# Recommendation-model scoring: embedding lookups, pairwise interactions and a three-layer MLP

A Trainium2 kernel in raw Bass, and a series of changes to it. Each change is traced through the code, then its result is given.

The kernel scores 512 samples in four tiles of 128 from dense features and 26 embedding tables. The 11 smallest tables are looked up on the PE as one-hot matmuls: ACT and DVE split each table into `high` and `low` parts and make the masks, and `s_used` counts the finished lookup steps. The other 15 tables are gathered row by row on the Pool queue into `emb` and transposed by the PE. A `Fori` loop on the PE then forms the 27 by 27 products of each tile in `prod`, transposes the selected pairs and runs the three layers (the last tile's third layer comes after the loop), while unrolled loops on DVE and ACT evacuate PSUM and pack the next tile into `xT`. Hand-placed semaphores such as `s_ready`, `s_prod`, `s_pair`, `s_l1` and `s_l2` order every handover of a buffer or PSUM bank between engines.

## The inputs

The reference program's inputs, by name, type and shape:

~~~text
r_dense_features: float32 [512, 128]
ids: int32 [512, 26]
tbl_0: float32 [12500, 128]
tbl_1: float32 [12500, 128]
tbl_2: float32 [1000, 128]
tbl_3: float32 [125000, 128]
tbl_4: float32 [1250, 128]
tbl_5: float32 [12500, 128]
tbl_6: float32 [1250, 128]
tbl_7: float32 [12500, 128]
tbl_8: float32 [1250, 128]
tbl_9: float32 [12500, 128]
tbl_10: float32 [1000, 128]
tbl_11: float32 [12500, 128]
tbl_12: float32 [1000, 128]
tbl_13: float32 [1000, 128]
tbl_14: float32 [1250, 128]
tbl_15: float32 [1000, 128]
tbl_16: float32 [1000, 128]
tbl_17: float32 [12500, 128]
tbl_18: float32 [1250, 128]
tbl_19: float32 [12500, 128]
tbl_20: float32 [1250, 128]
tbl_21: float32 [1250, 128]
tbl_22: float32 [1250, 128]
tbl_23: float32 [1250, 128]
tbl_24: float32 [1000, 128]
tbl_25: float32 [1000, 128]
W_top1: float32 [607, 512]
b_top1: float32 [512]
W_top2: float32 [512, 256]
b_top2: float32 [256]
W_top3: float32 [256, 1]
~~~

## The kernel

This version passes the check below.

~~~python
from contextlib import ExitStack
import numpy as np
import concourse.bass as bass
from concourse import mybir
F32 = mybir.dt.float32
F32R = mybir.dt.float32r
I16 = mybir.dt.int16
I32 = mybir.dt.int32
ALU = mybir.AluOpType
ACT = mybir.ActivationFunctionType
P = 128
BATCH = 512
D = 128
TABLES = 26
SLOTS = TABLES + 1
SLOT_PITCH = 32
HID1, HID2 = 512, 256
TILES = BATCH // P
RESIDENT = 11
GATHERED = TABLES - RESIDENT
FIRST_SLOT = 1 + RESIDENT
GROUPS = [(0, 4), (4, 4), (8, 4), (12, 3)]
NG = len(GROUPS)
T_BANKS = 3
PAIRS = [tuple(range(r, min(r + 2, RESIDENT))) for r in range(0, RESIDENT, 2)]
RAW_PAIRS = 3
SPLIT_PAIRS = 2
MASKS = 6
PIECE = 4
AHEAD = 3
ON_ACT = [0, 1, 1, 1, 1, 0]
QUADS = 4
MATMULS = P // QUADS
HALF = (SLOTS - 1) // 2
ROW_PITCH = 40
K_ROWS = 9
K_PAIRS = K_ROWS * HALF
K_TILES = SLOTS // K_ROWS
SPREAD = 2
WARM_UP, WARM_KEEP = 6, 10
B1, B2, W3, ROW_ID = 0, HID1 // P, HID1 // P + HID2 // P, HID1 // P + 2 * (HID2 // P)
W1D, W1P, W2, W_END = 0, 2 * HID1, (2 + K_TILES) * HID1, (2 + K_TILES) * HID1 + (HID1 // P) * HID2
def build(nc, dense_t, ids, spread_ids, pair_ids, other_ids, resident, gathered, weights, out):
    n_rows = [a.shape[1] // (len(p) * D) for a, p in zip(resident, PAIRS) for _ in p]
    kinds = sorted(set(n_rows))
    row_id = {n: ROW_ID + sum(kinds[:i]) for i, n in enumerate(kinds)}
    most = max(n_rows)
    first_step = [sum(n_rows[p[0]] for p in PAIRS[:b]) for b in range(len(PAIRS) + 1)]
    pieces = n_rows[0] // PIECE
    assert n_rows[0] == n_rows[1] == pieces * PIECE
    def made_on_dve(b, k):
        return first_step[b] + k + 1 - sum(ON_ACT[:b + 1])
    with ExitStack() as ctx:
        def sb(name, shape, dt=F32):
            return ctx.enter_context(nc.sbuf_tensor(name, shape, dt))
        def sem(name):
            return ctx.enter_context(nc.semaphore(name))
        ids_sb = sb("ids_sb", [P, ids.shape[1]], I32)
        col_sb = ids_sb[:, TILES * GATHERED:].bitcast(F32)
        emb = sb("emb", [P, 2 * GATHERED, D])
        ident = sb("ident", [P, P])
        table = sb("table", [P, RAW_PAIRS, 2 * most * D])
        high = sb("high", [P, SPLIT_PAIRS, 2 * most * D], F32R)
        low = sb("low", [P, SPLIT_PAIRS, 2 * most * D], F32R)
        ids_h = sb("ids_h", [P, RESIDENT, BATCH], I16)
        id_rows = sb("id_rows", [SPREAD, BATCH], I16)
        id_exact = sb("id_exact", [SPREAD, BATCH], F32R)
        row_of = sb("row_of", [SPREAD, SPREAD, P], F32R)
        mask = sb("mask", [P, MASKS, 2, BATCH], F32R)
        apart = sb("apart", [P, 2, BATCH], I16)
        known = sb("known", [D, 1 + RESIDENT, BATCH])
        xT = sb("xT", [D, MATMULS, QUADS, SLOT_PITCH])
        inter_s = sb("inter_s", [P, SLOTS * (ROW_PITCH + 1) + 1])
        pairs_s = sb("pairs_s", [P, K_TILES, K_PAIRS])
        pairs = sb("pairs", [P, K_TILES, P])
        w_sb = sb("w_sb", [P, W_END])
        w1_sum = sb("w1_sum", [P, HID1])
        h1 = sb("h1", [P, HID1 // P, P])
        h2 = sb("h2", [P, HID2 // P, P])
        table_load = sb("table_load", [1, 2])
        y_row = sb("y_row", [1, BATCH])
        prod = ctx.enter_context(nc.psum_tensor("prod", [P, MATMULS, SLOT_PITCH], F32))
        half_bank = [prod[:, h * MATMULS // 2:(h + 1) * MATMULS // 2, :].rearrange("p j g -> p (j g)")
                     for h in range(2)]
        bank = [ctx.enter_context(nc.psum_tensor(f"bank{i}", [P, 512], F32)) for i in range(6)]
        l1_bank = [bank[0], bank[1]]
        pt_bank = [bank[2], half_bank[0], half_bank[1]]
        l2_bank = bank[2]
        y_bank = bank[2]
        t_bank = [bank[3], bank[4], bank[5]]
        id_bank = l1_bank
        look_banks = [l1_bank, half_bank] * 3
        s_ids = sem("s_ids")
        s_warm = sem("s_warm")
        s_spread_ids = sem("s_spread_ids")
        s_pair_ids = sem("s_pair_ids")
        s_other_ids = sem("s_other_ids")
        s_id_exact = sem("s_id_exact")
        s_spread = sem("s_spread")
        s_ids_h = sem("s_ids_h")
        s_ids_h_dve = sem("s_ids_h_dve")
        s_piece = [sem(f"s_piece{i}") for i in range(2 * pieces)]
        s_table = {b: sem(f"s_table{b}") for b in range(1, len(PAIRS))}
        s_dense = sem("s_dense")
        s_w = sem("s_w")
        s_gather = [[sem(f"s_gather{i}_{g}") for g in range(NG)] for i in range(2)]
        s_first = sem("s_first")
        s_zero = sem("s_zero")
        s_ident = sem("s_ident")
        s_w1sum = sem("s_w1sum")
        s_mask = sem("s_mask")
        s_apart = sem("s_apart")
        s_mask_act = sem("s_mask_act")
        s_used = sem("s_used")
        s_high_piece = sem("s_high_piece")
        s_low_piece = sem("s_low_piece")
        s_high = sem("s_high")
        s_low = sem("s_low")
        s_known = sem("s_known")
        s_ready = sem("s_ready")
        s_kept_last = sem("s_kept_last")
        s_tr = sem("s_tr")
        s_pack = [sem(f"s_pack{g}") for g in range(NG)]
        s_prod = sem("s_prod")
        s_blk = sem("s_blk")
        s_wrap = sem("s_wrap")
        s_pick = [sem(f"s_pick{k}") for k in range(K_TILES)]
        s_ptr = sem("s_ptr")
        s_pair = [sem(f"s_pair{k}") for k in range(K_TILES)]
        s_l1 = sem("s_l1")
        s_h1_act = sem("s_h1_act")
        s_h1_dve = sem("s_h1_dve")
        s_l2 = sem("s_l2")
        s_h2 = sem("s_h2")
        s_l3 = sem("s_l3")
        s_y = sem("s_y")
        s_out = sem("s_out")
        blocks = inter_s[:, 0:SLOTS * ROW_PITCH].rearrange("s (g f) -> s g f", f=ROW_PITCH)
        def part_of(part, slots, r):
            n = n_rows[r] * D
            return part[:, r // 2 % slots, r % 2 * n:(r % 2 + 1) * n]
        def raw(r):
            return part_of(table, RAW_PAIRS, r)
        def split(part, r):
            return part_of(part, SPLIT_PAIRS, r)
        def piece(part, i):
            n = PIECE * D
            return part(i % 2)[:, i // 2 * n:(i // 2 + 1) * n]
        def raw_piece(i):
            n = PIECE * D
            first = (i % 2 * n_rows[0] + i // 2 * PIECE) * D
            return resident[0][:, first:first + n]
        warm = high[:, 1, 0:P].bitcast(F32)
        def looked(r):
            return look_banks[r // 2][r % 2][:, 0:BATCH]
        def made(step):
            return mask[:, step % MASKS, :, :]
        def partners(k):
            first = (ROW_PITCH + 1) * K_ROWS * k + 1
            rows = inter_s[:, first:first + K_ROWS * (ROW_PITCH + 1)]
            return rows.rearrange("s (g f) -> s g f", g=K_ROWS)[:, :, 0:HALF]
        def picked(k):
            return pairs_s[:, k, :].rearrange("s (g f) -> s g f", g=K_ROWS)
        def slots(first, n):
            return xT[:, :, :, first:first + n].rearrange("d j q f -> d q j f")
        def group_bank(g):
            return t_bank[g % T_BANKS]
        def pack(t, g):
            first, n = GROUPS[g]
            return (slots(FIRST_SLOT + first, n),
                    group_bank(g)[:, 0:n * P].rearrange("d (f q j) -> d q j f", f=n, q=QUADS))
        def pack_known(t, first, n):
            return (slots(first, n), known[:, first:first + n, t * P:(t + 1) * P].rearrange(
                "d f (q j) -> d q j f", q=QUADS))
        def pack_looked(r):
            return (slots(1 + r, 1), looked(r)[:, 0:P].rearrange("d (f q j) -> d q j f", f=1, q=QUADS))
        def keep_looked(r):
            return known[:, 1 + r, :], looked(r)
        def rows(t, c):
            return emb[:, t % 2 * GATHERED + c, :]
        def w1_pairs(k):
            return w_sb[0:K_PAIRS, W1P + k * HID1:W1P + (k + 1) * HID1]
        block = ctx.enter_context(nc.Block())
        @block.sync
        def _(sp):
            sp.dma_start(ids_sb[:], ids).then_inc(s_ids, 16)
            for i in range(2 * pieces):
                sp.dma_start(piece(raw, i), raw_piece(i)).then_inc(s_piece[i], 16)
            for b in range(1, len(PAIRS)):
                if b == RAW_PAIRS:
                    sp.dma_start(known[:, 0, :], dense_t).then_inc(s_dense, 16)
                    sp.wait_ge(s_low_piece, 2 * pieces)
                elif b > RAW_PAIRS:
                    sp.wait_ge(s_low, 2 * (b - RAW_PAIRS))
                sp.dma_start(table[:, b % RAW_PAIRS, 0:resident[b].shape[1]], resident[b]).then_inc(s_table[b], 16)
                if b == 1:
                    sp.dma_start(ids_h[:, 2:4, :], pair_ids.partition_broadcast(P)).then_inc(s_pair_ids, 16)
                if b == 2:
                    sp.dma_start(ids_h[:, 4:, :], other_ids.partition_broadcast(P)).then_inc(s_other_ids, 16)
                if b == RAW_PAIRS:
                    sp.dma_start(w_sb[:], weights).then_inc(s_w, 16)
            sp.wait_ge(s_y, 1 + TILES)
            sp.dma_start(out.rearrange("b o -> o b"), y_row[:]).then_inc(s_out, 16)
            sp.wait_ge(s_out, 16)
        @block.gpsimd
        def _(pool):
            nc.gpsimd.memset(ident[:], 0.0).then_inc(s_zero, 1)
            pool.wait_ge(s_zero, 1)
            nc.gpsimd.affine_select(out=ident[:], in_=ident[:], compare_op=ALU.not_equal, fill=1.0, base=0,
                                    pattern=[[-1, P]], channel_multiplier=1).then_inc(s_ident, 1)
            pool.wait_ge(s_ids, 16)
            def hold(t, i):
                if (t, i) == (2, 10):
                    pool.wait_ge(s_prod, 1)
                if (t, i) == (3, 0):
                    pool.wait_ge(s_l1, 2)
                if (t, i) == (3, 4):
                    pool.wait_ge(s_prod, 2)
                if (t, i) == (3, 9):
                    pool.wait_ge(s_l1, 4)
                if (t, i) == (3, 13):
                    pool.wait_ge(s_prod, 3)
            for t in range(TILES):
                for g, (first, n) in enumerate(GROUPS):
                    if t >= 2:
                        pool.wait_ge(s_tr, NG * (t - 2) + g + 1)
                    for c in range(first, first + n):
                        hold(t, c)
                        i = t * GATHERED + c
                        nc.gpsimd.indirect_dma_start(
                            out=rows(t, c), out_offset=None, in_=gathered[c],
                            in_offset=bass.IndirectOffsetOnAxis(ap=ids_sb[:, i:i + 1], axis=0),
                        ).then_inc(s_gather[t % 2][g], 16)
        @block.tensor
        def _(pe):
            def upper(r, k):
                nc.tensor.matmul(looked(r), split(high, r)[:, k * D:(k + 1) * D], made(k)[:, r, :],
                                 start=(k == 0), stop=False)
            def lower(r, k):
                return nc.tensor.matmul(looked(r), split(low, r)[:, k * D:(k + 1) * D], made(k)[:, r, :],
                                        start=False, stop=(k == n_rows[r] - 1))
            def look_up_first():
                for i in range(pieces):
                    first = i * PIECE
                    ahead = range(first, first + (AHEAD if i == 0 else 1))
                    for r in PAIRS[0]:
                        pe.wait_ge(s_high_piece, 2 * i + r + 1)
                        for k in ahead:
                            if r == 0:
                                pe.wait_ge(s_mask, k + 1)
                            upper(r, k)
                    for r in PAIRS[0]:
                        pe.wait_ge(s_low_piece, 2 * i + r + 1)
                        for k in ahead:
                            mm = lower(r, k)
                            if r == 1:
                                mm.then_inc(s_used, 1)
                    for k in range(first + len(ahead), first + PIECE):
                        pe.wait_ge(s_mask, k + 1)
                        for r in PAIRS[0]:
                            upper(r, k)
                        for r in PAIRS[0]:
                            mm = lower(r, k)
                        mm.then_inc(s_used, 1)
            def look_up(b):
                n = n_rows[2 * b]
                for k in range(n):
                    step = first_step[b] + k
                    if k < ON_ACT[b]:
                        pe.wait_ge(s_mask_act, sum(ON_ACT[:b]) + k + 1)
                    else:
                        pe.wait_ge(s_mask, made_on_dve(b, k))
                    for part, s_part in ((high, s_high), (low, s_low)):
                        for r in PAIRS[b]:
                            if k == 0:
                                pe.wait_ge(s_part, r - 1)
                            mm = nc.tensor.matmul(looked(r), split(part, r)[:, k * D:(k + 1) * D],
                                                  made(step)[:, r % 2, :],
                                                  start=(k == 0 and part is high),
                                                  stop=(k == n - 1 and part is low))
                    mm.then_inc(s_used, 1)
            def turn(t, g):
                first, n = GROUPS[g]
                for i in range(n):
                    mm = nc.tensor.transpose(group_bank(g)[:, i * P:(i + 1) * P], rows(t, first + i), ident[:])
                mm.then_inc(s_tr, 1)
            def turn_first(g):
                if g >= T_BANKS:
                    pe.wait_ge(s_pack[g - T_BANKS], 1)
                pe.wait_ge(s_gather[0][g], 16 * GROUPS[g][1])
                turn(0, g)
            def turn_next(p, some):
                def bank_free(g):
                    if g >= T_BANKS:
                        pe.wait_ge(s_pack[g - T_BANKS], p + 1)
                with nc.tensor.If(p == 2):
                    for g in some:
                        bank_free(g)
                        pe.wait_ge(s_gather[0][g], 32 * GROUPS[g][1])
                        turn(2, g)
                with nc.tensor.Else():
                    with nc.tensor.If(p < TILES):
                        for g in some:
                            bank_free(g)
                            pe.wait_ge(s_gather[1][g], (p + 1) * (8 * GROUPS[g][1]))
                            turn(1, g)
            def layer1(n, weights, x, last):
                return nc.tensor.matmul(l1_bank[n // 2][:, (n % 2) * P:(n % 2 + 1) * P],
                                        weights[:, n * P:(n + 1) * P], x,
                                        start=(weights is w1_sum and n % 2 == 0), stop=last,
                                        skip_group_check=True)
            def turn_pairs(p, k):
                pe.wait_ge(s_pick[k], p)
                nc.tensor.transpose(pt_bank[k][0:K_PAIRS, 0:P], pairs_s[:, k, :], ident[:]).then_inc(s_ptr, 1)
            def dense_part(samples, some):
                for n in some:
                    layer1(n, w1_sum, known[:, 0, samples], False)
            def first_pairs(some):
                for n in some:
                    layer1(n, w1_pairs(0), pairs[0:K_PAIRS, 0, :], False)
            def keep_busy(n):
                for _ in range(n):
                    nc.tensor.matmul(half_bank[1][:, 0:P], warm, warm, start=True, stop=True)
            def spread():
                for r in range(SPREAD):
                    nc.tensor.matmul(id_bank[r][:], row_of[:, r, :], id_exact[:], start=True, stop=True
                                     ).then_inc(s_spread, 1)
            def result(p):
                pe.wait_ge(s_h2, p)
                for m in range(HID2 // P):
                    mm = nc.tensor.matmul(y_bank[0:1, 0:P], col_sb[:, W3 + m:W3 + m + 1],
                                          h2[:, m, :], start=(m == 0), stop=(m == HID2 // P - 1))
                mm.then_inc(s_l3, 1)
            pe.wait_ge(s_warm, 1)
            keep_busy(WARM_UP)
            pe.wait_ge(s_id_exact, 2)
            spread()
            keep_busy(WARM_KEEP)
            look_up_first()
            pe.wait_ge(s_ident, 1)
            for b in range(1, len(PAIRS)):
                if b <= NG:
                    turn_first(b - 1)
                if b >= 2:
                    pe.wait_ge(s_known, 2 * b - 2)
                look_up(b)
            with nc.tensor.Fori(1, TILES + 1) as p:
                pe.wait_ge(s_ready, 2 * p)
                for i in range(MATMULS):
                    for q in range(QUADS):
                        x = xT[:, i, q, 0:SLOTS]
                        mm = nc.tensor.matmul(prod[SLOT_PITCH * q:SLOT_PITCH * q + SLOTS, i, 0:SLOTS], x, x,
                                              start=True, stop=True)
                mm.then_inc(s_prod, 1)
                with nc.tensor.If(p > 1):
                    result(p - 1)
                turn_next(p, (0, 1))
                samples = bass.ds((p - 1) * P, P)
                dense_part(samples, (0, 1))
                pe.wait_ge(s_y, p)
                turn_pairs(p, 0)
                dense_part(samples, (2, 3))
                pe.wait_ge(s_pair[0], p)
                first_pairs((0, 1))
                turn_pairs(p, 1)
                turn_pairs(p, 2)
                first_pairs((2, 3))
                for n in range(HID1 // P):
                    for k in range(1, K_TILES):
                        if n == 0:
                            pe.wait_ge(s_pair[k], p)
                        mm = layer1(n, w1_pairs(k), pairs[0:K_PAIRS, k, :], k == K_TILES - 1)
                    if n % 2:
                        mm.then_inc(s_l1, 1)
                turn_next(p, (2, 3))
                for half in range(2):
                    pe.wait_ge((s_h1_act, s_h1_dve)[half], p)
                    for m in range(HID2 // P):
                        for c in (2 * half, 2 * half + 1):
                            first = W2 + c * HID2 + m * P
                            mm = nc.tensor.matmul(l2_bank[:, m * P:(m + 1) * P], w_sb[:, first:first + P], h1[:, c, :],
                                                  start=(m == 0 and c == 0), stop=(c == HID1 // P - 1),
                                                  skip_group_check=True)
                mm.then_inc(s_l2, 1)
            result(TILES)
        @block.vector
        def _(dve):
            def pack_group(t, g):
                dve.wait_ge(s_tr, t * NG + g + 1)
                nc.vector.tensor_copy(*pack(t, g)).then_inc(s_ready if g == 2 else s_pack[g], 1)
            def make_mask(b, k):
                step = first_step[b] + k
                if step >= MASKS:
                    dve.wait_ge(s_used, step - MASKS + 1)
                row, n = row_id[n_rows[2 * b]] + k, len(PAIRS[b])
                nc.vector.tensor_scalar(made(step)[:, 0:n, :], ids_h[:, 2 * b:2 * b + n, :], col_sb[:, row:row + 1], None,
                                        ALU.is_equal).then_inc(s_mask, 1)
            def lower_part(r):
                b = r // 2
                if b >= SPLIT_PAIRS:
                    dve.wait_ge(s_used, first_step[b - SPLIT_PAIRS + 1])
                dve.wait_ge(s_high, r - 1)
                nc.vector.tensor_tensor(split(low, r), raw(r), split(high, r).bitcast(F32),
                                        ALU.subtract).then_inc(s_low, 1)
            def lower_pieces(i):
                for j in (2 * i, 2 * i + 1):
                    dve.wait_ge(s_high_piece, j + 1)
                    nc.vector.tensor_tensor(piece(lambda r: split(low, r), j), piece(raw, j),
                                            piece(lambda r: split(high, r), j).bitcast(F32),
                                            ALU.subtract).then_inc(s_low_piece, 1)
            nc.vector.memset(table_load[:], 0.0).then_inc(s_first, 1)
            nc.vector.memset(warm, 1.0).then_inc(s_warm, 1)
            dve.wait_ge(s_ident, 1)
            nc.vector.tensor_copy(row_of[:], ident[0:SPREAD, 0:SPREAD].unsqueeze(2).to_broadcast([SPREAD, SPREAD, P])
                                  ).then_inc(s_id_exact, 1)
            dve.wait_ge(s_spread_ids, 16)
            nc.vector.tensor_copy(id_exact[:], id_rows[:]).then_inc(s_id_exact, 1)
            dve.wait_ge(s_spread, 2)
            nc.vector.tensor_copy(ids_h[:, 1, :], id_bank[1][:]).then_inc(s_ids_h_dve, 1)
            dve.wait_ge(s_ids, 16)
            dve.wait_ge(s_ids_h, 1)
            dve.wait_ge(s_ids_h_dve, 1)
            for k in range(AHEAD):
                make_mask(0, k)
            lower_pieces(0)
            make_mask(0, AHEAD)
            lower_pieces(1)
            for k in range(AHEAD + 1, n_rows[0]):
                make_mask(0, k)
            for b in range(1, len(PAIRS)):
                if b == 1:
                    dve.wait_ge(s_pair_ids, 16)
                else:
                    dve.wait_ge(s_other_ids, 16)
                lower_part(PAIRS[b][0])
                for k in range(ON_ACT[b], n_rows[2 * b]):
                    make_mask(b, k)
                    if k == ON_ACT[b] and len(PAIRS[b]) > 1:
                        lower_part(PAIRS[b][1])
            dve.wait_ge(s_w, 16)
            nc.vector.tensor_tensor(w1_sum[:], w_sb[:, W1D:W1D + HID1], w_sb[:, W1D + HID1:W1D + 2 * HID1],
                                    ALU.add).then_inc(s_w1sum, 1)
            dve.wait_ge(s_used, first_step[-1])
            nc.vector.tensor_copy(*keep_looked(RESIDENT - 1)).then_inc(s_kept_last, 1)
            nc.vector.tensor_copy(*pack_looked(RESIDENT - 1)).then_inc(s_ready, 1)
            for t in range(TILES):
                more = t + 1 < TILES
                dve.wait_ge(s_prod, t + 1)
                if t >= 1:
                    dve.wait_ge(s_pick[1], t)
                for rows in (slice(0, K_ROWS), slice(K_ROWS, SLOTS)):
                    nc.vector.transpose(blocks[:, rows, 0:MATMULS],
                                        prod[:, :, rows].rearrange("p j g -> p g j")).then_inc(s_blk, 1)
                dve.wait_ge(s_blk, 2 * t + 2)
                nc.vector.tensor_copy(blocks[:, SLOTS - HALF:SLOTS, SLOTS:SLOTS + HALF],
                                      blocks[:, SLOTS - HALF:SLOTS, 0:HALF]).then_inc(s_wrap, 1)
                dve.wait_ge(s_wrap, t + 1)
                nc.vector.tensor_copy(picked(2), partners(2)).then_inc(s_pick[2], 1)
                if more:
                    pack_group(t + 1, 0)
                dve.wait_ge(s_ptr, t * K_TILES + 3)
                nc.vector.tensor_copy(pairs[0:K_PAIRS, 2, :], pt_bank[2][0:K_PAIRS, 0:P]).then_inc(s_pair[2], 1)
                dve.wait_ge(s_l1, t * 2 + 2)
                for n in (2, 3):
                    h = nc.vector.tensor_scalar(h1[:, n, :], l1_bank[1][:, (n - 2) * P:(n - 1) * P],
                                                col_sb[:, B1 + n:B1 + n + 1], 0.0, ALU.add, ALU.max)
                h.then_inc(s_h1_dve, 1)
                if more:
                    pack_group(t + 1, 2)
        @block.scalar
        def _(act):
            def pack_group(t, g):
                act.wait_ge(s_tr, t * NG + g + 1)
                nc.scalar.copy(*pack(t, g)).then_inc(s_ready if g == 3 and t else s_pack[g], 1)
            def keep(b):
                act.wait_ge(s_used, first_step[b + 1])
                for r in PAIRS[b]:
                    nc.scalar.copy(*keep_looked(r)).then_inc(s_known, 1)
            def upper_parts(b):
                if b >= SPLIT_PAIRS:
                    act.wait_ge(s_used, first_step[b - SPLIT_PAIRS + 1])
                else:
                    act.wait_ge(s_used, 1)
                act.wait_ge(s_table[b], 16)
                for r in PAIRS[b]:
                    nc.scalar.copy(split(high, r), raw(r)).then_inc(s_high, 1)
            def upper_pieces():
                for j in range(2 * pieces):
                    act.wait_ge(s_piece[j], 16)
                    nc.scalar.copy(piece(lambda r: split(high, r), j), piece(raw, j)).then_inc(s_high_piece, 1)
            def make_mask(b, k):
                if b == 1:
                    act.wait_ge(s_pair_ids, 16)
                else:
                    act.wait_ge(s_other_ids, 16)
                step = first_step[b] + k
                made_here = sum(ON_ACT[:b]) + k
                act.wait_ge(s_used, step - MASKS + 1)
                if made_here:
                    act.wait_ge(s_mask_act, made_here)
                row = row_id[n_rows[2 * b]] + k
                nc.scalar.activation(apart[:], ids_h[:, 2 * b:2 * b + 2, :], ACT.Abs,
                                     bias=col_sb[:, row:row + 1], scale=-1.0).then_inc(s_apart, 1)
                act.wait_ge(s_apart, made_here + 1)
                nc.scalar.activation(made(step), apart[:], ACT.Relu, bias=1.0, scale=-1.0
                                     ).then_inc(s_mask_act, 1)
            def bring_ids(r):
                act.wait_ge(s_spread, r + 1)
                nc.scalar.copy(ids_h[:, r, :], id_bank[r][:]).then_inc(s_ids_h, 1)
            act.dma_start(id_rows[:], spread_ids).then_inc(s_spread_ids, 16)
            act.wait_ge(s_first, 1)
            nc.scalar.activation(table_load[0:1, 1:2], table_load[0:1, 0:1], ACT.Relu).then_inc(s_y, 1)
            bring_ids(0)
            upper_pieces()
            upper_parts(1)
            make_mask(1, 0)
            for b in range(len(PAIRS) - 2):
                keep(b)
                upper_parts(b + 2)
                pack_group(0, b)
                if ON_ACT[b + 2]:
                    make_mask(b + 2, 0)
            act.wait_ge(s_dense, 16)
            act.wait_ge(s_known, 8)
            nc.scalar.copy(*pack_known(0, 0, 9))
            keep(4)
            act.wait_ge(s_known, 10)
            nc.scalar.copy(*pack_known(0, 9, 2)).then_inc(s_ready, 1)
            for t in range(TILES):
                more = t + 1 < TILES
                for k in (0, 1):
                    if k == 0:
                        act.wait_ge(s_blk, 2 * t + 1)
                    else:
                        act.wait_ge(s_wrap, t + 1)
                    nc.scalar.copy(picked(k), partners(k)).then_inc(s_pick[k], 1)
                for k in (0, 1):
                    act.wait_ge(s_ptr, t * K_TILES + k + 1)
                    nc.scalar.copy(pairs[0:K_PAIRS, k, :], pt_bank[k][0:K_PAIRS, 0:P]).then_inc(s_pair[k], 1)
                if more:
                    pack_group(t + 1, 1)
                    if t == 0:
                        act.wait_ge(s_kept_last, 1)
                    nc.scalar.copy(*pack_known(t + 1, 0, 1 + RESIDENT))
                act.wait_ge(s_l1, t * 2 + 1)
                for n in (0, 1):
                    h = nc.scalar.activation(h1[:, n, :], l1_bank[0][:, n * P:(n + 1) * P], ACT.Relu,
                                             bias=col_sb[:, B1 + n:B1 + n + 1])
                h.then_inc(s_h1_act, 1)
                if more:
                    pack_group(t + 1, 3)
                act.wait_ge(s_l2, t + 1)
                for m in range(HID2 // P):
                    h = nc.scalar.activation(h2[:, m, :], l2_bank[:, m * P:(m + 1) * P], ACT.Relu,
                                             bias=col_sb[:, B2 + m:B2 + m + 1])
                h.then_inc(s_h2, 1)
                act.wait_ge(s_l3, t + 1)
                nc.scalar.copy(y_row[0:1, t * P:(t + 1) * P], y_bank[0:1, 0:P]).then_inc(s_y, 1)
def kernel(**inputs):
    import concourse.bacc as bacc
    from concourse.bass_utils import run_bass_kernel_spmd
    tables = [np.asarray(inputs[f"tbl_{f}"]) for f in range(TABLES)]
    by_size = sorted(range(TABLES), key=lambda f: tables[f].shape[0])
    small = by_size[:RESIDENT]
    large = sorted(by_size[RESIDENT:])
    feature = [0] + [f + 1 for f in small + large]
    def padded(a, rows):
        return np.pad(a, ((0, rows - a.shape[0]), (0, 0)))
    per_part = {f: -(-tables[f].shape[0] // P) for f in small}
    resident = {f: padded(tables[f], P * per_part[f]) for f in small}
    row_of = {}
    for a in range(SLOTS):
        for b in range(a + 1, SLOTS):
            row_of[a, b] = D + len(row_of)
    order = []
    for g in range(SLOTS):
        for k in range(1, HALF + 1):
            a, b = feature[g], feature[(g + k) % SLOTS]
            order.append(row_of[min(a, b), max(a, b)])
    w1 = np.asarray(inputs["W_top1"])
    w2 = np.asarray(inputs["W_top2"])
    pair_rows = w1[order].reshape(K_TILES, K_PAIRS, HID1)
    ids = np.asarray(inputs["ids"], dtype=np.int32)
    per_tile = ids.reshape(TILES, P, TABLES)
    columns = [np.asarray(inputs[name]).reshape(-1, P).T for name in ("b_top1", "b_top2", "W_top3")]
    row_id = [np.arange(P * n, dtype=np.float32).reshape(P, n) for n in sorted(set(per_part.values()))]
    arrays = {
        "dense_t": np.asarray(inputs["r_dense_features"]).T,
        "ids": np.concatenate([per_tile[t][:, large] for t in range(TILES)]
                              + [c.astype(np.float32).view(np.int32) for c in map(np.ascontiguousarray, columns + row_id)],
                              axis=1),
        "spread_ids": ids[:, small[:SPREAD]].T.astype(np.int16),
        "pair_ids": ids[:, small[2:4]].T.astype(np.int16),
        "other_ids": ids[:, small[4:]].T.astype(np.int16),
        **{f"resident{b}": np.concatenate([resident[small[r]].reshape(P, -1) for r in pair], axis=1)
           for b, pair in enumerate(PAIRS)},
        **{f"tbl_{f}": tables[f] for f in large},
        "weights": np.concatenate([w1[:D], w1[w1.shape[0] - D:]] + [padded(k, P) for k in pair_rows]
                                  + list(w2.reshape(-1, P, HID2)), axis=1),
    }
    nc = bacc.Bacc("TRN2", target_bir_lowering=False, num_devices=1)
    sent, aps = {}, {}
    for name, a in arrays.items():
        a = np.ascontiguousarray(a)
        sent[f"in_{name}"] = a
        aps[name] = nc.dram_tensor(f"in_{name}", a.shape, mybir.dt.from_np(a.dtype), kind="ExternalInput").ap()
    out = nc.dram_tensor("out_y", (BATCH, 1), F32, kind="ExternalOutput").ap()
    build(nc, aps["dense_t"], aps["ids"], aps["spread_ids"], aps["pair_ids"], aps["other_ids"],
          [aps[f"resident{b}"] for b in range(len(PAIRS))], [aps[f"tbl_{f}"] for f in large],
          aps["weights"], out)
    r = run_bass_kernel_spmd(nc, [sent], core_ids=[0])
    return r.results[0]["out_y"]
~~~

## The check

Each version is built for the chip and then run in the instruction-level simulator with its race detector on. The run must end, and the outputs must be finite and agree with the reference within bounds. A version can fail by a data race (a PSUM bank conflict among them), a semaphore race, a deadlock, NaN or inf, wrong values, a read of memory that it has not written, or a refusal by the build. The simulator fills memory that was never written with NaN and refuses most reads of bytes that still belong to an earlier tile.

## Change 1, to the kernel above

~~~diff
--- before.py
+++ after.py
@@ -210,6 +210,14 @@
                                     pattern=[[-1, P]], channel_multiplier=1).then_inc(s_ident, 1)
             pool.wait_ge(s_ids, 16)
             def hold(t, i):
+                if (t, i) == (1, 0):
+                    pool.wait_ge(s_used, first_step[2])
+                if (t, i) == (1, 8):
+                    pool.wait_ge(s_used, first_step[3] + 2)
+                if (t, i) == (2, 0):
+                    pool.wait_ge(s_used, first_step[4] + 3)
+                if (t, i) == (2, 6):
+                    pool.wait_ge(s_used, first_step[5] + 3)
                 if (t, i) == (2, 10):
                     pool.wait_ge(s_prod, 1)
                 if (t, i) == (3, 0):
~~~

The change adds four waits on `s_used` to `hold`, so that the Pool queue issues parts of the gathers for tiles 1 and 2 later. Two things are to be checked: whether the PE reaches each awaited `s_used` count without needing a gather queued behind that wait, and whether the highest target, `first_step[5] + 3`, is no more than the number of increments `s_used` receives.

`s_used` rises by one per lookup step on the PE: `n_rows[0]` times in `look_up_first` and `n_rows[2 * b]` times in each `look_up(b)`. The four targets are reached in `look_up(1)`, `look_up(3)`, `look_up(4)` and `look_up(5)`, all before the `Fori`. Up to there the PE needs gathers only in `turn_first(0)` to `turn_first(3)`, which wait on `s_gather[0][g]` for 64, 64, 64 and 48. Those are the 15 gathers of tile 0, issued before `hold(1, 0)`. ACT's `pack_group(0, b)` waits only for tile 0's `s_tr`. Rows of tiles 1 and 2 are first wanted by `turn_next`, inside the loop, so no wait closes a circle.

The total of `s_used` is `first_step[6]`, which is `first_step[5] + n_rows[10]`. `small` is sorted by size, so `n_rows[10]` is no less than `n_rows[0]`, and the assert makes that a multiple of `PIECE`, hence at least 4. The target asks for 3 beyond `first_step[5]`, so it is met. The `s_tr` waits that guard reuse of `emb` stay in place.

Verdict: it passes the check.

Result: the version passed the check.

## Change 2, on top of change 1

~~~diff
--- before.py
+++ after.py
@@ -19,6 +19,7 @@
 RESIDENT = 11
 GATHERED = TABLES - RESIDENT
 FIRST_SLOT = 1 + RESIDENT
+KNOWN_ON_DVE = 6
 GROUPS = [(0, 4), (4, 4), (8, 4), (12, 3)]
 NG = len(GROUPS)
 T_BANKS = 3
@@ -37,7 +38,8 @@
 K_PAIRS = K_ROWS * HALF
 K_TILES = SLOTS // K_ROWS
 SPREAD = 2
-WARM_UP, WARM_KEEP = 6, 10
+WARM_UP, WARM_KEEP = 4, 7
+WARM_COLUMNS = 64
 B1, B2, W3, ROW_ID = 0, HID1 // P, HID1 // P + HID2 // P, HID1 // P + 2 * (HID2 // P)
 W1D, W1P, W2, W_END = 0, 2 * HID1, (2 + K_TILES) * HID1, (2 + K_TILES) * HID1 + (HID1 // P) * HID2
 def build(nc, dense_t, ids, spread_ids, pair_ids, other_ids, resident, gathered, weights, out):
@@ -85,11 +87,11 @@
         bank = [ctx.enter_context(nc.psum_tensor(f"bank{i}", [P, 512], F32)) for i in range(6)]
         l1_bank = [bank[0], bank[1]]
         pt_bank = [bank[2], half_bank[0], half_bank[1]]
-        l2_bank = bank[2]
+        l2_bank = [bank[2], bank[0]]
         y_bank = bank[2]
         t_bank = [bank[3], bank[4], bank[5]]
         id_bank = l1_bank
-        look_banks = [l1_bank, half_bank] * 3
+        look_banks = [l1_bank, half_bank, l1_bank, half_bank, l1_bank, [y_bank]]
         s_ids = sem("s_ids")
         s_warm = sem("s_warm")
         s_spread_ids = sem("s_spread_ids")
@@ -107,7 +109,6 @@
         s_first = sem("s_first")
         s_zero = sem("s_zero")
         s_ident = sem("s_ident")
-        s_w1sum = sem("s_w1sum")
         s_mask = sem("s_mask")
         s_apart = sem("s_apart")
         s_mask_act = sem("s_mask_act")
@@ -131,7 +132,8 @@
         s_h1_act = sem("s_h1_act")
         s_h1_dve = sem("s_h1_dve")
         s_l2 = sem("s_l2")
-        s_h2 = sem("s_h2")
+        s_h2_act = sem("s_h2_act")
+        s_h2_dve = sem("s_h2_dve")
         s_l3 = sem("s_l3")
         s_y = sem("s_y")
         s_out = sem("s_out")
@@ -334,8 +336,8 @@
                     nc.tensor.matmul(id_bank[r][:], row_of[:, r, :], id_exact[:], start=True, stop=True
                                      ).then_inc(s_spread, 1)
             def result(p):
-                pe.wait_ge(s_h2, p)
                 for m in range(HID2 // P):
+                    pe.wait_ge((s_h2_act, s_h2_dve)[m], p)
                     mm = nc.tensor.matmul(y_bank[0:1, 0:P], col_sb[:, W3 + m:W3 + m + 1],
                                           h2[:, m, :], start=(m == 0), stop=(m == HID2 // P - 1))
                 mm.then_inc(s_l3, 1)
@@ -365,6 +367,7 @@
                 turn_next(p, (0, 1))
                 samples = bass.ds((p - 1) * P, P)
                 dense_part(samples, (0, 1))
+                pe.wait_ge(s_kept_last, 1)
                 pe.wait_ge(s_y, p)
                 turn_pairs(p, 0)
                 dense_part(samples, (2, 3))
@@ -386,10 +389,10 @@
                     for m in range(HID2 // P):
                         for c in (2 * half, 2 * half + 1):
                             first = W2 + c * HID2 + m * P
-                            mm = nc.tensor.matmul(l2_bank[:, m * P:(m + 1) * P], w_sb[:, first:first + P], h1[:, c, :],
-                                                  start=(m == 0 and c == 0), stop=(c == HID1 // P - 1),
-                                                  skip_group_check=True)
-                mm.then_inc(s_l2, 1)
+                            mm = nc.tensor.matmul(l2_bank[m][:, 0:P], w_sb[:, first:first + P], h1[:, c, :],
+                                                  start=(c == 0), stop=(c == HID1 // P - 1))
+                        if half:
+                            mm.then_inc(s_l2, 1)
             result(TILES)
         @block.vector
         def _(dve):
@@ -447,10 +450,10 @@
                         lower_part(PAIRS[b][1])
             dve.wait_ge(s_w, 16)
             nc.vector.tensor_tensor(w1_sum[:], w_sb[:, W1D:W1D + HID1], w_sb[:, W1D + HID1:W1D + 2 * HID1],
-                                    ALU.add).then_inc(s_w1sum, 1)
+                                    ALU.add)
             dve.wait_ge(s_used, first_step[-1])
+            nc.vector.tensor_copy(*pack_looked(RESIDENT - 1)).then_inc(s_ready, 1)
             nc.vector.tensor_copy(*keep_looked(RESIDENT - 1)).then_inc(s_kept_last, 1)
-            nc.vector.tensor_copy(*pack_looked(RESIDENT - 1)).then_inc(s_ready, 1)
             for t in range(TILES):
                 more = t + 1 < TILES
                 dve.wait_ge(s_prod, t + 1)
@@ -468,6 +471,11 @@
                     pack_group(t + 1, 0)
                 dve.wait_ge(s_ptr, t * K_TILES + 3)
                 nc.vector.tensor_copy(pairs[0:K_PAIRS, 2, :], pt_bank[2][0:K_PAIRS, 0:P]).then_inc(s_pair[2], 1)
+                if more:
+                    if t == 0:
+                        dve.wait_ge(s_known, RESIDENT - 1)
+                        dve.wait_ge(s_kept_last, 1)
+                    nc.vector.tensor_copy(*pack_known(t + 1, 1 + RESIDENT - KNOWN_ON_DVE, KNOWN_ON_DVE))
                 dve.wait_ge(s_l1, t * 2 + 2)
                 for n in (2, 3):
                     h = nc.vector.tensor_scalar(h1[:, n, :], l1_bank[1][:, (n - 2) * P:(n - 1) * P],
@@ -475,6 +483,9 @@
                 h.then_inc(s_h1_dve, 1)
                 if more:
                     pack_group(t + 1, 2)
+                dve.wait_ge(s_l2, 2 * t + 2)
+                nc.vector.tensor_scalar(h2[:, 1, :], l2_bank[1][:, 0:P], col_sb[:, B2 + 1:B2 + 2], 0.0,
+                                        ALU.add, ALU.max).then_inc(s_h2_dve, 1)
         @block.scalar
         def _(act):
             def pack_group(t, g):
@@ -547,9 +558,7 @@
                     nc.scalar.copy(pairs[0:K_PAIRS, k, :], pt_bank[k][0:K_PAIRS, 0:P]).then_inc(s_pair[k], 1)
                 if more:
                     pack_group(t + 1, 1)
-                    if t == 0:
-                        act.wait_ge(s_kept_last, 1)
-                    nc.scalar.copy(*pack_known(t + 1, 0, 1 + RESIDENT))
+                    nc.scalar.copy(*pack_known(t + 1, 0, 1 + RESIDENT - KNOWN_ON_DVE))
                 act.wait_ge(s_l1, t * 2 + 1)
                 for n in (0, 1):
                     h = nc.scalar.activation(h1[:, n, :], l1_bank[0][:, n * P:(n + 1) * P], ACT.Relu,
@@ -557,11 +566,9 @@
                 h.then_inc(s_h1_act, 1)
                 if more:
                     pack_group(t + 1, 3)
-                act.wait_ge(s_l2, t + 1)
-                for m in range(HID2 // P):
-                    h = nc.scalar.activation(h2[:, m, :], l2_bank[:, m * P:(m + 1) * P], ACT.Relu,
-                                             bias=col_sb[:, B2 + m:B2 + m + 1])
-                h.then_inc(s_h2, 1)
+                act.wait_ge(s_l2, 2 * t + 1)
+                nc.scalar.activation(h2[:, 0, :], l2_bank[0][:, 0:P], ACT.Relu,
+                                     bias=col_sb[:, B2:B2 + 1]).then_inc(s_h2_act, 1)
                 act.wait_ge(s_l3, t + 1)
                 nc.scalar.copy(y_row[0:1, t * P:(t + 1) * P], y_bank[0:1, 0:P]).then_inc(s_y, 1)
 def kernel(**inputs):
~~~

The change moves the last lookup to `y_bank`, splits layer 2 over `bank[2]` and `bank[0]`, and shares `pack_known` and `h2` between DVE and ACT. Two things are to be checked: whether `keep_looked` finishes reading `bank[2]` before `turn_pairs` writes it, and whether `bank[0]` passes between `l1_bank[0]` and `l2_bank[1]` only after its readers have finished.

`look_up(5)` accumulates table 10 in `bank[2]`. DVE reads it in `pack_looked`, which increments `s_ready`, and then in `keep_looked`, which increments `s_kept_last`. In the PE's first pass `result` is skipped, `turn_next` writes `t_bank` and `dense_part` writes `l1_bank`. The first new write to `bank[2]` is `turn_pairs(p, 0)`, behind `pe.wait_ge(s_kept_last, 1)`, so both reads are over.

ACT reads `l1_bank[0]` for n = 0 and 1 on its strict FIFO queue, and the second read increments `s_h1_act`. The PE awaits that before its first layer 2 matmul, so `bank[0]` is free for `l2_bank[1]`. DVE reads it once `s_l2` is `2 * t + 2` and increments `s_h2_dve`. The next pass awaits that in `result(p - 1)`, ahead of `dense_part(samples, (0, 1))`. ACT reads `l2_bank[0]` from `2 * t + 1`, when the layer 2 matmuls still to come write only `bank[0]`, and `s_h2_act` precedes the next write to `bank[2]`, the one to `y_bank` in `result`.

ACT packs slots 0 to 5 and DVE slots 6 to 11, each before its own `s_ready` increment for that tile.

Verdict: it passes the check.

Result: the version passed the check.

## Change 3, on top of change 2

~~~diff
--- before.py
+++ after.py
@@ -330,7 +330,7 @@
                     layer1(n, w1_pairs(0), pairs[0:K_PAIRS, 0, :], False)
             def keep_busy(n):
                 for _ in range(n):
-                    nc.tensor.matmul(half_bank[1][:, 0:P], warm, warm, start=True, stop=True)
+                    nc.tensor.matmul(half_bank[1][:, 0:WARM_COLUMNS], warm, warm[:, 0:WARM_COLUMNS], start=True, stop=True)
             def spread():
                 for r in range(SPREAD):
                     nc.tensor.matmul(id_bank[r][:], row_of[:, r, :], id_exact[:], start=True, stop=True
~~~

The change makes `keep_busy` stream `WARM_COLUMNS` (64) columns of `warm` into as many columns of `half_bank[1]`, instead of `P`. Two things are to be checked: whether the sliced `warm` operand and the narrowed output agree in shape and cover only written bytes, and whether every later reader of `half_bank[1]` sees only columns written by a matmul group that starts afresh.

`warm` is `high[:, 1, 0:P].bitcast(F32)`, 128 partitions by 128 columns. DVE's `memset(warm, 1.0)` fills all of it and increments `s_warm`, which the PE awaits before `keep_busy(WARM_UP)`. As stationary operand `warm` gives 128 output partitions, and `warm[:, 0:WARM_COLUMNS]` gives 64 output columns. The output `half_bank[1][:, 0:WARM_COLUMNS]` is 128 by 64, 256 bytes per partition within one 2048-byte bank. Shapes agree, and every byte read was written.

No engine reads the `keep_busy` result. The next writer of `half_bank[1]` is `look_up(1)` for r = 3. Its first matmul has `start` true and covers `BATCH` = 512 columns, the whole bank on all 128 partitions. The Trainium skill's PSUM page says such a first matmul clears the bank's written bits and overwrites its output, so the old 64 columns add nothing and the columns no longer warmed are written all the same. ACT's `keep(1)` reads after `s_used` reaches `first_step[2]`. After the later `prod` matmuls and `turn_pairs(p, 2)`, DVE reads from this bank only bytes that they or these lookups wrote.

Verdict: it passes the check.

Result: the version passed the check.

## Change 4, on top of change 2

~~~diff
--- before.py
+++ after.py
@@ -38,8 +38,8 @@
 K_PAIRS = K_ROWS * HALF
 K_TILES = SLOTS // K_ROWS
 SPREAD = 2
-WARM_UP, WARM_KEEP = 4, 7
-WARM_COLUMNS = 64
+WARM_UP, WARM_KEEP = 6, 10
+WARM_COLUMNS = 32
 B1, B2, W3, ROW_ID = 0, HID1 // P, HID1 // P + HID2 // P, HID1 // P + 2 * (HID2 // P)
 W1D, W1P, W2, W_END = 0, 2 * HID1, (2 + K_TILES) * HID1, (2 + K_TILES) * HID1 + (HID1 // P) * HID2
 def build(nc, dense_t, ids, spread_ids, pair_ids, other_ids, resident, gathered, weights, out):
@@ -330,7 +330,7 @@
                     layer1(n, w1_pairs(0), pairs[0:K_PAIRS, 0, :], False)
             def keep_busy(n):
                 for _ in range(n):
-                    nc.tensor.matmul(half_bank[1][:, 0:P], warm, warm, start=True, stop=True)
+                    nc.tensor.matmul(half_bank[1][:, 0:WARM_COLUMNS], warm, warm[:, 0:WARM_COLUMNS], start=True, stop=True)
             def spread():
                 for r in range(SPREAD):
                     nc.tensor.matmul(id_bank[r][:], row_of[:, r, :], id_exact[:], start=True, stop=True
~~~

The change narrows the `keep_busy` matmuls to 32 columns through `WARM_COLUMNS` and sets `WARM_UP, WARM_KEEP` to 6 and 10. Two things are to be checked: whether `warm[:, 0:WARM_COLUMNS]` and the output slice of `half_bank[1]` form a legal matmul over written bytes, and whether all the `keep_busy` reads of `warm` precede the `upper_parts(1)` write to that part of `high`.

`warm` spans 128 partitions and 128 columns, all set to 1.0 by a DVE memset that the PE awaits through `s_warm`. The stationary operand `warm` contracts over 128 partitions into 128 output rows, and the moving operand `warm[:, 0:WARM_COLUMNS]` supplies 32 columns. `half_bank[1][:, 0:WARM_COLUMNS]` is 128 by 32, which is 128 bytes per partition of one bank. The matmul is legal and reads only written bytes.

The PE now issues 6 + 10 = 16 `keep_busy` matmuls, all before `look_up_first`. The first increment of `s_used` is on `lower(1, 0)` inside `look_up_first`. The Trainium skill's page on TensorE states that matmuls start and complete in program order, so a count of 1 means that all 16 have finished.

`upper_parts(1)` takes the branch `act.wait_ge(s_used, 1)` before it copies table 2 into `high[:, 1, ...]`, the bytes of `warm`. ACT's earlier `upper_pieces` writes tables 0 and 1, which lie in slot 0 of `high`. The last read of `warm` therefore precedes its overwrite.

Verdict: it passes the check.

Result: the version passed the check.

## Change 5, to the kernel above

~~~diff
--- before.py
+++ after.py
@@ -38,6 +38,7 @@
 K_TILES = SLOTS // K_ROWS
 SPREAD = 2
 WARM_UP, WARM_KEEP = 6, 10
+WARM_COLUMNS = 32
 B1, B2, W3, ROW_ID = 0, HID1 // P, HID1 // P + HID2 // P, HID1 // P + 2 * (HID2 // P)
 W1D, W1P, W2, W_END = 0, 2 * HID1, (2 + K_TILES) * HID1, (2 + K_TILES) * HID1 + (HID1 // P) * HID2
 def build(nc, dense_t, ids, spread_ids, pair_ids, other_ids, resident, gathered, weights, out):
@@ -89,7 +90,7 @@
         y_bank = bank[2]
         t_bank = [bank[3], bank[4], bank[5]]
         id_bank = l1_bank
-        look_banks = [l1_bank, half_bank] * 3
+        look_banks = [l1_bank, half_bank, l1_bank, half_bank, l1_bank, [y_bank]]
         s_ids = sem("s_ids")
         s_warm = sem("s_warm")
         s_spread_ids = sem("s_spread_ids")
~~~

The change sends the last resident table's lookup to `y_bank` instead of `half_bank[0]`, and defines `WARM_COLUMNS`. Two things are to be checked: whether `s_ready` orders the DVE reads of `bank[2]` in `keep_looked` and `pack_looked` before `turn_pairs` writes that bank, and whether `looked` indexes the one-element list `[y_bank]` only at position 0.

DVE ends its lookup phase with `keep_looked(RESIDENT - 1)` and then `pack_looked(RESIDENT - 1)`, both reading `bank[2]`, and the second increments `s_ready`. The other early `s_ready` increment is ACT's, on `pack_known(0, 9, 2)`; every later one follows `s_prod`. `pe.wait_ge(s_ready, 2 * p)` asks for 2 in the first pass, so it needs both. The Trainium skill's PSUM page states that VectorE's queue is strict FIFO and that an attached increment fires on completion, so the 512-column read ahead of `pack_looked` is over too. In that pass `result` is skipped, and `turn_pairs(p, 0)` is the first PE write to `bank[2]`, well behind the wait.

`looked(r)` takes `look_banks[r // 2][r % 2]`. `PAIRS[5]` is `(10,)`, so `look_up(5)` asks for position 0 of `[y_bank]`, and so do the two DVE copies. ACT's `keep(b)` runs for b = 0 to 4 and never reaches index 5. `y_bank` is assigned above `look_banks` and has 512 columns, exactly `BATCH`. Before `look_up(5)` nothing uses `bank[2]`, and its first matmul has `start` true.

Verdict: it passes the check.

Result: the version passed the check.
